# Chunked decay linear attention with gated output, then grouped mixture-of-experts

A Trainium2 kernel in raw Bass, and a series of changes to it. Each change is traced through the code, then its result is given.

The kernel handles two halves of the batch; each half runs a preparation phase, an attention loop over `KV` groups and `ROWS` rows, and an expert loop over `SLICES` weight slices. Sync streams weights in pieces through the two slots of `stage`; the scalar engine rounds operands to a high part, the Pool or vector engine forms the low remainder, and the tensor engine multiplies such split operands with three matmuls in `mm3`. Vector code rotates, weighs, gates and adds results into `acc`, with the normalisation and output projection of one attention step carried out during the next. Explicit semaphores order everything: `wait` names a count within the current step, `before` the same count one step earlier. `end_phase` drains the compute engines and holds them on `phase` between phases.

## The inputs

The reference program's inputs, by name, type and shape:

~~~text
L0_attn_hidden_states: float32 [4, 512, 512]
L0_attn_Wq: float32 [4096, 512]
L0_attn_Wk: float32 [1024, 512]
L0_attn_Wv: float32 [1024, 512]
L0_attn_Wo: float32 [512, 4096]
L0_attn_Wg: float32 [4096, 512]
L0_attn_Win: float32 [32, 512]
L0_attn_dt_bias: float32 [32]
L0_attn_A_log_bias: float32 [32]
L0_attn_gnorm_w: float32 [128]
L0_ffn_router_w: float32 [512, 16]
L0_ffn_router_b: float32 [16]
L0_ffn_router_bias: float32 [16]
L0_ffn_ew1: float32 [16, 512, 128]
L0_ffn_eb1: float32 [16, 128]
L0_ffn_ew2: float32 [16, 512, 128]
L0_ffn_eb2: float32 [16, 128]
L0_ffn_ew3: float32 [16, 128, 512]
L0_ffn_eb3: float32 [16, 512]
L0_ffn_sw1: float32 [512, 256]
L0_ffn_sb1: float32 [256]
L0_ffn_sw2: float32 [512, 256]
L0_ffn_sb2: float32 [256]
L0_ffn_sw3: float32 [256, 512]
L0_ffn_sb3: float32 [512]
~~~

## The kernel

This version passes the check below. Parts that the changes do not touch are left out, as marked.

~~~python
from contextlib import ExitStack
import numpy as np
import concourse.bass as bass
from concourse import mybir
F32 = mybir.dt.float32
F32R = mybir.dt.float32r
ALU = mybir.AluOpType
ACT = mybir.ActivationFunctionType
AX = mybir.AxisListType
P = 128
HID = 512
KC = HID // P
H, KV, D = 32, 8, 128
HG = H // KV
B, L = 4, 512
NCH = L // P
HALVES = 2
ROWS = B // HALVES
NT = ROWS * NCH
TOK = NT * P
E, GROUPS = 16, 4
EG = E // GROUPS
SLICES = E + 2
RMS_EPS = 1e-5
LN_EPS = 1e-5
MASKED = -1e30
LW = H + E
STEPS = KV * ROWS
ATT_PIECES = 6 + 14 * KV
FFN_PIECES = 4 * (SLICES + 1)
HALF_PIECES = ATT_PIECES + FFN_PIECES
PW = 3 * 512 // 4
BLOCKS = ROWS * SLICES
CONSTS = 16
CONST_DMAS = 9
def build(nc, x, wq, wg, wkv, wo, wlog, dtb, alog, gnw, rb, rbias, w123, b1, b2, b3, cos, sin, gdram, out):
    ctx = ExitStack()
    with ctx:
        def sb(name, shape, dt=F32):
            return ctx.enter_context(nc.sbuf_tensor(name, shape, dt))
        def pb(name):
            return ctx.enter_context(nc.psum_tensor(name, [P, 512], F32))
# ... lines 43 to 118 left out
        def small(i):
            o = NT * LW + i * NH8
            return gflat[:, o:o + NH8].rearrange("p (t n) -> p t n", t=NT)
# ... lines 122 to 127 left out
        def route(o, n):
            return rflat[:, KC * LW + o:KC * LW + o + NT * n].rearrange("p (t n) -> p t n", t=NT)
# ... lines 130 to 134 left out
        PJ = [pb("PJ0"), pb("PJ1")]
        SC, TR, YI, YE, CS, OU = [pb(n) for n in ("SC", "TR", "YI", "YE", "CS", "OU")]
        STEP_N = {}
        def step_sem(name, n):
            s_ = ctx.enter_context(nc.semaphore(name))
            STEP_N[name] = (s_, n)
            return s_
        def sem(name):
            return ctx.enter_context(nc.semaphore(name))
# ... lines 144 to 150 left out
        LAGGED = {"oproj", "rsln", "rms", "zhi", "z", "accd", "zlo"}
        S = {k: sem("s_" + k) for k in per_step}
# ... lines 153 to 198 left out
        def value(name, s, half, k):
            n = per_step[name]
            if name in LAGGED:
                s = s + half
            return n * (s + 1) + k
        class At:
            def __init__(self, eng, s, half):
                self.eng, self.s, self.half = eng, s, half
            def wait(self, name, k):
                self.put(S[name], value(name, self.s, self.half, k))
            def before(self, name, k):
                self.put(S[name], value(name, self.s, self.half, k - per_step[name]))
            def put(self, semaphore, count):
                if self.eng is nc.sync:
                    hold(self.eng, semaphore, count)
                else:
                    self.eng.wait_ge(semaphore, count)
        def piece_base(half):
            return half * HALF_PIECES
        NPH = 3
        def hold(eng, semaphore, count):
            eng.wait_ge(semaphore, count)
            eng.sem_inc(passed, 1)
        def end_phase(eng, half, k):
            eng.drain().then_inc(phase, 1)
            hold(eng, phase, half * (4 * NPH) + 4 * (k + 2))
        def wkvflat(t, j):
            return t[:, 2 * j:2 * j + 2, :].rearrange("p a b -> p (a b)")
        HH, HL = [vwh, sth], [vwl, stl]
        FW = [(wqfh, wqfl), (wgfh, wgfl)]
        def z_lo(pool, at, c):
            at.wait("zhi", c + 1)
            nc.gpsimd.tensor_tensor(zl[:], yb[:, c, :], zh[:].bitcast(F32), ALU.subtract).then_inc(S["zlo"], 1)
        block = ctx.enter_context(nc.Block())
        @block.sync
        def _(sp):
# ... lines 235 to 243 left out
            for dst, src in ((cosb[:], cos), (sinb[:], sin), (dtbb[:], dtb.partition_broadcast(P)),
                             (nA[:], alog.partition_broadcast(P)), (rbb[:], rb.partition_broadcast(P)),
                             (rbiasb[:], rbias.partition_broadcast(P)), (gn[:], gnw), (b1t[:], b1), (b2t[:], b2)):
                sp.dma_start(dst, src).then_inc(const_in, 16)
            def piece(half, n, src):
                hold(sp, wsplit_lo, piece_base(half) + n[0] + 1)
                sp.dma_start(stage[:, n[1], 0:src.shape[-1]], src).then_inc(stg[n[1]], 16)
            with sp.Fori(0, HALVES) as half:
                hold(sp, out_done, (half + 1) * 32)
                xv = x[bass.ds(half, 1), :, :, :].rearrange("o t p n -> p (o t) n")
                for j in range(2):
                    sp.dma_start(acc[:, 4 * j:4 * j + 4, :], xv[:, 4 * j:4 * j + 4, :]).then_inc(x_in[j], 16)
                hold(sp, phase, half * (4 * NPH) + 4)
                sp.wait_ge(const_made, CONSTS)
                sp.dma_start(wlraw, wlog).then_inc(wl_in, 16)
                sp.dma_start(b3t, b3).then_inc(b3_in, 16)
                for j in range(2):
                    piece(half, (j, j % 2), wkv[0, j])
                for j in range(4):
                    piece(half, (2 + j, j % 2), wq[0, j])
                for a in range(2):
                    hold(sp, gt_copied, half * 2 + a + 1)
                    for t in range(4):
                        sp.dma_start(gdram[bass.ds(half, 1), :, 4 * a + t, :].rearrange("o h i -> (o h) i"),
                                     gT[t * H:(t + 1) * H, a, :]).then_inc(g_out, 16)
                hold(sp, g_out, (half + 1) * (16 * 8))
                hold(sp, phase, half * (4 * NPH) + 8)
                with sp.Fori(0, KV) as kv:
                    kvn = (kv + 1) % KV
                    for b in range(ROWS):
                        s = half * STEPS + kv * ROWS + b
                        at = At(sp, s, half)
                        def gload(c):
                            if c < 2:
                                at.before("expg", c + 2)
                                at.before("gmask", c + 3)
                            elif c == 2:
                                at.wait("gmask", 1)
                            else:
                                at.wait("expg", 1)
                                at.wait("gmask", 2)
                            src = gdram[bass.ds(half, 1), bass.ds(kv * HG, HG), b * NCH + c, :]
                            src = src.rearrange("o h i -> (o h) i").partition_broadcast(P)
                            sp.dma_start(gbc[:, c % 2, :].rearrange("p (h i) -> p h i", h=HG), src).then_inc(
                                gb_in[c % 2], 16)
                        def att_piece(j, src):
                            piece(half, (6 + kv * 14 + j, j % 2), src)
                        def row(w, k, j):
                            return w[bass.ds(k, 1), j].rearrange("o p n -> (o p) n")
# ... lines 293 to 302 left out
                            gload(3)
                        else:
                            gload(0)
                            gload(1)
                            att_piece(6, row(wo, kv, 2))
                            att_piece(7, row(wo, kv, 3))
                            gload(2)
                            att_piece(8, row(wkv, kvn, 0))
                            att_piece(9, row(wkv, kvn, 1))
                            gload(3)
                            att_piece(10, row(wq, kvn, 0))
                            att_piece(11, row(wq, kvn, 1))
                            att_piece(12, row(wq, kvn, 2))
                            att_piece(13, row(wq, kvn, 3))
                def ffn_pieces(e, n0):
                    for i in range(4):
                        piece(half, (ATT_PIECES + n0 + i, i % 2),
                              w123[bass.ds(e, 1), :, i * PW:(i + 1) * PW].rearrange("o p n -> (o p) n"))
                ffn_pieces(0, 0)
                with sp.Fori(0, SLICES // 2) as ep:
                    for j in range(2):
                        ffn_pieces((ep * 2 + j + 1) % SLICES, ep * 8 + 4 * j + 4)
                hold(sp, phase, half * (4 * NPH) + 16)
                ov = out[bass.ds(half, 1), :, :, :].rearrange("o t p n -> p (o t) n")
                for j in range(2):
                    sp.dma_start(ov[:, 4 * j:4 * j + 4, :], acc[:, 4 * j:4 * j + 4, :]).then_inc(out_done, 16)
            sp.wait_ge(out_done, (HALVES + 1) * 32)
        @block.gpsimd
        def _(pool):
            g = nc.gpsimd
            made = [0]
            def link(ins):
                made[0] += 1
                ins.then_inc(const_made, 1)
                pool.wait_ge(const_made, made[0])
            for t, v in ((ones, 1.0), (ident, 0.0), (upper, 1.0), (amask, 0.0), (before, 1.0), (lneps, LN_EPS),
                         (rmseps, RMS_EPS), (one, 1.0), (gate18, 1.0), (rs, 1.0)):
# ... lines 340 to 350 left out
            def split_lo(half, n, hi_out, lo_out):
                pool.wait_ge(wsplit_hi, piece_base(half) + n[0] + 1)
                g.tensor_tensor(lo_out, stage[:, n[1], 0:lo_out.shape[-1]], hi_out.bitcast(F32), ALU.subtract).then_inc(wsplit_lo, 1)
            with pool.Fori(0, HALVES) as half:
                for j in range(2):
# ... lines 356 to 359 left out
                with pool.Fori(0, KV) as kv:
                    for b in range(ROWS):
                        s = half * STEPS + kv * ROWS + b
                        at = At(pool, s, half)
                        def w_lo(j, hi_out, lo_out):
                            split_lo(half, (6 + kv * 14 + j, j % 2), hi_out, lo_out)
                        def gmasked(c):
                            pool.wait_ge(gb_in[c % 2], (s * 2 + c // 2 + 1) * 16)
                            if c < 2:
                                at.before("wlo", c + 3)
                            else:
                                at.wait("wlo", c - 1)
                            g.tensor_tensor(gm[:, c % 2, :].rearrange("p (h i) -> p h i", h=HG),
                                            gbc[:, c % 2, :].rearrange("p (h i) -> p h i", h=HG),
                                            amask[:].unsqueeze(1).broadcast_to([P, HG, P]),
                                            ALU.add).then_inc(S["gmask"], 1)
                        def rope_lo(i, hi, lo):
                            at.wait("ropehi", i + 1)
                            g.tensor_tensor(lo, t2[:, (5 * b + i) % 2, :], hi.bitcast(F32),
                                            ALU.subtract).then_inc(S["ropelo"], 1)
                        gmasked(0)
                        rope_lo(0, kh[:], kl[:])
                        z_lo(pool, at, 0)
                        at.wait("vhi", 1)
                        g.tensor_tensor(vl[:], vf[:], vh[:].bitcast(F32), ALU.subtract).then_inc(S["vlo"], 1)
                        for j in range(4):
                            rope_lo(j + 1, qh[:, j, :], ql[:, j, :])
                            if j == 0:
                                gmasked(1)
                            else:
                                for i in ((0, 1), (2, 3), ())[j - 1]:
                                    if b == 0:
                                        w_lo(i, wgh[:, i, :], wgl[:, i, :])
                                    else:
                                        w_lo(4 + i, woh[:, i, :], wol[:, i, :])
                        for c in range(NCH - 1):
                            z_lo(pool, at, c + 1)
                            if b == 1:
                                for j in (2 * c, 2 * c + 1):
                                    if j < 2:
                                        w_lo(8 + j, wkvflat(wkvh, j), wkvflat(wkvl, j))
                                    else:
                                        w_lo(8 + j, wqh[:, j - 2, :], wql[:, j - 2, :])
                            if c < 2:
                                gmasked(c + 2)
                at = At(pool, half * STEPS + STEPS, half)
                for c in range(NCH):
                    z_lo(pool, at, c)
                end_phase(pool, half, 1)
                def ffn_lo(j, n0):
                    for i in range(4):
                        o = slice(i * PW, (i + 1) * PW)
                        split_lo(half, (ATT_PIECES + n0 + i, i % 2), FW[j][0][:, o], FW[j][1][:, o])
                ffn_lo(0, 0)
                with pool.Fori(0, SLICES // 2) as ep:
                    for j in range(2):
                        for blk in range(2):
                            f = half * BLOCKS + ep * 4 + 2 * j + blk
                            pool.wait_ge(f_hi, f + 1)
                            g.tensor_tensor(HL[blk][:], gm[:, blk, :], HH[blk][:].bitcast(F32),
                                            ALU.subtract).then_inc(f_lo, 1)
                            if blk == 0:
                                ffn_lo(1 - j, ep * 8 + 4 * j + 4)
                end_phase(pool, half, 2)
        @block.scalar
        def _(act):
            a = nc.scalar
            def split_hi(half, n, hi_out, scale=None):
                act.wait_ge(stg[n[1]], ((piece_base(half) + n[0] - n[1]) // 2 + 1) * 16)
                if scale is not None:
                    src = stage[:, n[1], 0:hi_out.shape[-1]]
                    a.activation(src, src, ACT.Copy, scale=scale[0]).then_inc(wscaled, 1)
                    act.wait_ge(wscaled, scale[1])
                a.activation(hi_out, stage[:, n[1], 0:hi_out.shape[-1]], ACT.Copy).then_inc(wsplit_hi, 1)
            act.wait_ge(const_in, 16 * CONST_DMAS)
            act.wait_ge(const_made, CONSTS)
            a.activation(gn[:], gn[:], ACT.Copy, scale=0.5).then_inc(aseq, 1)
            a.activation(b1t[:], b1t[:], ACT.Copy, scale=0.5).then_inc(aseq, 1)
            a.activation(nA[:], nA[:], ACT.Exp).then_inc(aseq, 1)
            act.wait_ge(aseq, 3)
            with act.Fori(0, HALVES) as half:
# ... lines 441 to 454 left out
                act.wait_ge(to_act, half * 4 + 2)
                a.activation(ee, ee, ACT.Exp, scale=-1.0).then_inc(to_dve, 1)
                act.wait_ge(to_act, half * 4 + 3)
                a.activation(ll, uu, ACT.Ln).then_inc(to_dve, 1)
# ... lines 459 to 461 left out
                end_phase(act, half, 0)
                def rms_batch(at, half):
                    at.before("ssqc", 4)
                    a.activation(rs[:], rs[:], ACT.Ln, scale=1.0 / D, bias=rmseps[:, 0:1]).then_inc(S["rsln"], 1)
                    at.wait("rsln", 1)
                    a.activation(rs[:], rs[:], ACT.Exp, scale=-0.5).then_inc(S["rms"], 1)
                def z_hi(at, c):
                    at.wait("z", c + 1)
                    if c == 0:
                        at.before("oproj", 4)
                    else:
                        at.wait("oproj", c)
                    a.activation(zh[:], yb[:, c, :], ACT.Copy).then_inc(S["zhi"], 1)
                with act.Fori(0, KV) as kv:
                    for b in range(ROWS):
                        s = half * STEPS + kv * ROWS + b
                        at = At(act, s, half)
                        def w_hi(j, hi_out, scale=None):
                            split_hi(half, (6 + kv * 14 + j, j % 2), hi_out, scale)
                        def head(kind, c, h):
                            return hcoef[:, b, kind, c, h:h + 1]
                        def rope_hi(i, hi):
                            at.wait("rope", i + 1)
                            a.activation(hi, t2[:, (5 * b + i) % 2, :], ACT.Copy).then_inc(S["ropehi"], 1)
                        def decay(c):
                            at.wait("gmask", c + 1)
                            for h in range(HG):
                                gv = gm[:, c % 2, h * P:(h + 1) * P]
                                ins = a.activation(gv, gv, ACT.Exp, bias=head(0, c, h))
                            ins.then_inc(S["dec"], 1)
                        def exp_g(c):
                            at.wait("zlo", c + 1)
                            a.activation(yb[:, c, :], gbc[:, c % 2, :], ACT.Exp).then_inc(S["expg"], 1)
                        def vw_hi(c):
                            if c:
                                at.wait("cstate", c)
                            else:
                                at.wait("vhi", 1)
                            for h in range(HG):
                                ins = a.activation(vwh[:, h * P:(h + 1) * P], vf[:, c * P:(c + 1) * P], ACT.Copy,
                                                   scale=head(2, c, h))
                            ins.then_inc(S["vwhi"], 1)
                        def weight_hi(i):
                            if b == 0:
                                w_hi(i, wgh[:, i, :])
                            else:
                                w_hi(4 + i, woh[:, i, :], (gn[:, 0:1], (half * KV + kv) * HG + i + 1))
                        def silu_gate(c):
                            at.wait("proj", 7 + c)
                            if c == 0:
                                at.before("u", 4)
                            a.activation(gate[:, c, :], PJ[c % 2][:], ACT.Tanh, scale=0.5).then_inc(S["tanh"], 1)
                        rms_batch(at, half)
                        at.wait("proj", 2)
                        a.activation(y2[:], PJ[1][:], ACT.Copy).then_inc(S["vraw"], 1)
                        rope_hi(0, kh[:])
                        z_hi(at, 0)
                        at.wait("tr", 1)
                        a.activation(vf[:], TR[:], ACT.Copy)
                        a.activation(vh[:], TR[:], ACT.Copy).then_inc(S["vhi"], 1)
                        rope_hi(1, qh[:, 0, :])
                        at.wait("coef", 1)
                        vw_hi(0)
                        at.wait("tr", 2)
                        a.activation(knh[:], TR[:, 0:3 * P].rearrange("p (a b) -> p a b", a=3),
                                     ACT.Copy).then_inc(S["knhi"], 1)
                        rope_hi(2, qh[:, 1, :])
                        weight_hi(0)
                        weight_hi(1)
                        decay(0)
                        rope_hi(3, qh[:, 2, :])
                        weight_hi(2)
                        weight_hi(3)
                        rope_hi(4, qh[:, 3, :])
                        silu_gate(0)
                        for c in range(NCH):
                            at.wait("wsc", c + 1)
                            if c:
                                at.wait("yintra", c)
                            a.activation(wfh[:], gm[:, c % 2, :], ACT.Copy).then_inc(S["whi"], 1)
                            if c < 3:
                                z_hi(at, c + 1)
                                at.wait("stt", c + 1)
                                if c:
                                    at.wait("yinter", c)
                                a.activation(sth[:], st[:], ACT.Copy).then_inc(S["sthi"], 1)
                                if b == 1:
                                    for j in (2 * c, 2 * c + 1):
                                        w_hi(8 + j, wkvflat(wkvh, j) if j < 2 else wqh[:, j - 2, :])
                                if c < 2:
                                    vw_hi(c + 1)
# ... lines 553 to 567 left out
                def ffn_hi(j, n0):
                    for i in range(4):
                        split_hi(half, (ATT_PIECES + n0 + i, i % 2), FW[j][0][:, i * PW:(i + 1) * PW])
                ffn_hi(0, 0)
                with act.Fori(0, SLICES // 2) as ep:
                    for j in range(2):
                        for blk in range(2):
# ... lines 575 to 580 left out
                            a.activation(t2[:, blk, :], up[:], ACT.Identity, scale=0.5, bias=bias)
                            a.activation(gm[:, blk, :], up[:], ACT.Tanh, scale=0.5, bias=bias).then_inc(f_act, 1)
                            act.wait_ge(f_mul, f + 3)
                            act.wait_ge(f_down, (f + half) * 4 + 4)
                            a.activation(HH[blk][:], gm[:, blk, :], ACT.Copy).then_inc(f_hi, 1)
                            if blk == 0:
                                act.wait_ge(f_down, (f + half) * 4 + 8)
                                ffn_hi(1 - j, ep * 8 + 4 * j + 4)
                end_phase(act, half, 2)
        @block.tensor
        def _(pe):
            def mm3(out_, a_hi, a_lo, b_hi, b_lo, first, last):
                nc.tensor.matmul(out_, a_hi, b_hi, start=first, stop=False)
                nc.tensor.matmul(out_, a_hi, b_lo, start=False, stop=False)
                return nc.tensor.matmul(out_, a_lo, b_hi, start=False, stop=last)
            pe.wait_ge(const_made, CONSTS)
            pe.wait_ge(const_in, 16 * CONST_DMAS)
            with pe.Fori(0, HALVES) as half:
# ... lines 599 to 624 left out
                for t in range(NT):
# ... lines 626 to 629 left out
                    if t:
                        pe.wait_ge(b3_added, half * NT + t)
                    nc.tensor.matmul(PJ[0][:], gateT, b3t, start=True, stop=True).then_inc(b3_done, 1)
                end_phase(pe, half, 0)
                def out_proj(at, c, row):
                    at.wait("zlo", c + 1)
                    if c == 0:
                        at.before("accd", 4)
                    else:
                        at.wait("accd", c)
                    for h in range(HG):
                        hs = slice(h * P, (h + 1) * P)
                        ins = mm3(OU[:], zh[:, hs], zl[:, hs], woh[:, h, :], wol[:, h, :], h == 0, h == HG - 1)
                    ins.then_inc(S["oproj"], 1)
                with pe.Fori(0, KV) as kv:
                    for b in range(ROWS):
# ... lines 646 to 648 left out
                        def weights(n):
                            pe.wait_ge(wsplit_lo, piece_base(half) + kv * 14 + 6 + n + 2)
                        def project(bank, wh_, wl_):
                            for k in range(KC):
                                ins = mm3(PJ[bank][:], wh_[k], wl_[k], xnh[:, k, rows], xnl[:, k, rows], k == 0,
                                          k == KC - 1)
                            ins.then_inc(S["proj"], 1)
                        def proj_q(j):
                            hs = slice(j * P, (j + 1) * P)
                            project(j % 2, [wqh[:, k, hs] for k in range(KC)], [wql[:, k, hs] for k in range(KC)])
                        def proj_g(j):
                            hs = slice(j * P, (j + 1) * P)
                            project(j % 2, [wgh[:, k, hs] for k in range(KC)], [wgl[:, k, hs] for k in range(KC)])
                        def scores(c):
                            if c == 0:
                                at.before("wsc", 4)
                            else:
                                at.wait("wsc", c)
                            cs = slice(c * P, (c + 1) * P)
                            mm3(SC[:].rearrange("p (h i) -> p h i", h=HG), kh[:, cs], kl[:, cs], qh[:, :, cs],
                                ql[:, :, cs], True, True).then_inc(S["score"], 1)
                        def chunk_state(c):
                            at.wait("vwlo", c + 1)
                            if c == 0:
                                at.before("stt", 3)
                            else:
                                at.wait("stt", c)
                            mm3(CS[:], knh[:, c, :], knl[:, c, :], vwh[:], vwl[:], True, True).then_inc(S["cstate"], 1)
                        def inter(c):
                            at.wait("stlo", c)
                            if c == 1:
                                at.before("yt", 3)
                            else:
                                at.wait("yt", c - 1)
                            cs = slice(c * P, (c + 1) * P)
                            for h in range(HG):
                                hs = slice(h * P, (h + 1) * P)
                                ins = mm3(YE[:, hs], sth[:, hs], stl[:, hs], qh[:, h, cs], ql[:, h, cs], True, True)
                            ins.then_inc(S["yinter"], 1)
                        def intra(c):
                            at.wait("wlo", c + 1)
                            if c == 0:
                                at.wait("vlo", 1)
                                at.before("y", 4)
                            else:
                                at.wait("y", c)
                            cs = slice(c * P, (c + 1) * P)
                            mm3(YI[:], vh[:, cs], vl[:, cs], wfh[:], wfl[:], True, True).then_inc(S["yintra"], 1)
                        def squares(c):
                            at.wait("ysq", c + 1)
                            if c:
                                at.wait("ssqc", c)
                            nc.tensor.matmul(TR[:], ones[:], y2[:], start=True, stop=True).then_inc(S["ssq"], 1)
# ... lines 702 to 761 left out
                def down(f, blk, j):
                    pe.wait_ge(f_lo, f + 2)
                    for t, bank in enumerate((SC, YI, YE, OU)):
                        ts = slice(t * P, (t + 1) * P)
                        pe.wait_ge(f_acc, (f + half) * 4 + t + 1)
                        mm3(bank[:], HH[blk][:, ts], HL[blk][:, ts], FW[j][0][:, 1024:1536], FW[j][1][:, 1024:1536],
                            True, True).then_inc(f_down, 1)
# ... lines 769 to 785 left out
        def _(dve):
            v = nc.vector
            PRO = 64
            dve.wait_ge(const_made, CONSTS)
            dve.wait_ge(const_in, 16 * CONST_DMAS)
            with dve.Fori(0, HALVES) as half:
                n = [0]
                def link(ins):
                    n[0] += 1
                    ins.then_inc(dseq, 1)
                    dve.wait_ge(dseq, half * PRO + n[0])
# ... lines 797 to 807 left out
                def normalise(t):
                    if t >= 2:
                        dve.wait_ge(xt_tr, half * NT + t - 1)
                    v.tensor_scalar(t2[:, t % 2, :], acc[:, t, :], mv[:, t, 0:1], rstd[:, t:t + 1], ALU.subtract,
                                    ALU.mult).then_inc(xt_made, 1)
# ... lines 813 to 823 left out
                def bc(ap, shape, axis):
                    return ap.unsqueeze(axis).broadcast_to(shape)
# ... lines 826 to 854 left out
                for i in range(2):
                    if i == 0:
                        dve.wait_ge(gtr, half + 1)
                    v.tensor_copy(gT[:, i, :], YE[:, i * P:(i + 1) * P]).then_inc(gt_copied, 1)
                link(v.tensor_reduce(sum1[:, :, 0], sm, AX.X, ALU.add))
# ... lines 860 to 862 left out
                def ranks(out_, vals, m, t0, nt):
                    w = nt * m * m
                    gt = yflat[:, 0:w].rearrange("p (t a b) -> p t a b", t=nt, a=m)
                    eq = yflat[:, 1024:1024 + w].rearrange("p (t a b) -> p t a b", t=nt, a=m)
                    vt = vals[:, t0:t0 + nt, :]
                    shape = [P, nt, m, m]
                    link(v.tensor_tensor(gt, bc(vt, shape, 2), bc(vt, shape, 3), ALU.is_gt))
                    link(v.tensor_tensor(eq, bc(vt, shape, 2), bc(vt, shape, 3), ALU.is_equal))
                    link(v.tensor_tensor(eq, eq, bc(before[:, 0:m, 0:m], shape, 1), ALU.mult))
                    link(v.tensor_tensor(gt, gt, eq, ALU.add))
                    link(v.tensor_reduce(out_[:, t0:t0 + nt, :], gt, AX.X, ALU.add))
# ... lines 874 to 881 left out
                ranks(rk, mk, E, 4, 4)
                v.scalar_tensor_tensor(gate18[:, :, 1:E + 1], rk, 2.0, sc_, ALU.is_lt, ALU.mult).then_inc(gate_made, 1)
                dve.wait_ge(to_dve, half * 5 + 5)
                v.tensor_tensor(wdec, wdec, dt, ALU.mult)
                for t in range(NT):
                    dve.wait_ge(gate_tr, half * NT + t + 1)
                    if t:
                        dve.wait_ge(b3_done, half * NT + t)
                    v.tensor_copy(gateT, OU[0:E + 1, 0:P]).then_inc(gateT_made, 1)
                    dve.wait_ge(b3_done, half * NT + t + 1)
                    v.tensor_tensor(acc[:, t, :], acc[:, t, :], PJ[0][:], ALU.add).then_inc(b3_added, 1)
                v.memset(yb[:], 0.0)
                v.memset(rs[:], 1.0)
                assert n[0] <= PRO
                dve.sem_inc(dseq, PRO - n[0])
                end_phase(dve, half, 0)
                def late_z(at, c):
                    at.wait("rms", 1)
                    at.before("u", c + 1)
                    v.tensor_tensor(yb[:, c, :], yb[:, c, :], rs[:, c, :], ALU.mult).then_inc(S["z"], 1)
                def late_acc(at, c, row):
                    at.wait("oproj", c + 1)
                    tile = acc[:, row * NCH + c, :]
                    v.tensor_tensor(tile, tile, OU[:], ALU.add).then_inc(S["accd"], 1)
                with dve.Fori(0, KV) as kv:
                    for b in range(ROWS):
                        s = half * STEPS + kv * ROWS + b
                        at = At(dve, s, half)
                        def head(kind, c, h):
                            return hcoef[:, b, kind, c, h:h + 1]
                        def rope(i, bank):
                            slot = (5 * b + i) % 2
                            at.wait("proj", (1, 3, 4, 5, 6)[i])
                            if i < 2:
                                at.before("ropelo", 4 + i)
# ... lines 917 to 927 left out
                            v.tensor_tensor(t2[hd:D, slot, :], PJ[bank][0:hd, :], sinb[hd:D, :],
                                            ALU.mult).then_inc(S["roperd"], 1)
                            at.wait("roperd", i + 1)
                            v.tensor_tensor(t2[:, slot, :], t1[:], t2[:, slot, :], ALU.add).then_inc(S["rope"], 1)
                        def weigh(c):
                            at.wait("score", c + 1)
                            at.wait("dec", c + 1)
                            for h in range(HG):
                                hs = slice(h * P, (h + 1) * P)
                                ins = v.scalar_tensor_tensor(gm[:, c % 2, hs], SC[:, hs], head(1, c, h),
                                                             gm[:, c % 2, hs], ALU.mult, ALU.mult)
                            ins.then_inc(S["wsc"], 1)
                        def vw_lo(c):
                            at.wait("vwhi", c + 1)
                            for h in range(HG):
                                hs = slice(h * P, (h + 1) * P)
                                ins = v.scalar_tensor_tensor(vwl[:, hs], vf[:, c * P:(c + 1) * P], head(2, c, h),
                                                             vwh[:, hs].bitcast(F32), ALU.mult, ALU.subtract)
                            ins.then_inc(S["vwlo"], 1)
                        v.tensor_copy(hcoef[:, b], coef[:, :, b * NCH:(b + 1) * NCH, bass.ds(kv * HG, HG)]).then_inc(
                            S["coef"], 1)
                        at.wait("coef", 1)
                        def gated(c):
                            at.wait("tanh", c + 1)
                            v.scalar_tensor_tensor(gate[:, c, :], gate[:, c, :], 1.0, PJ[c % 2][:], ALU.add,
                                                   ALU.mult).then_inc(S["gated"], 1)
                        rope(0, 0)
                        late_z(at, 0)
# ... lines 956 to 959 left out
                        v.tensor_tensor(knl[:], TR[:, 0:3 * P].rearrange("p (a b) -> p a b", a=3),
                                        knh[:].bitcast(F32), ALU.subtract).then_inc(S["knlo"], 1)
                        rope(3, 0)
                        rope(4, 1)
                        gated(0)
                        weigh(0)
                        for c in range(NCH):
                            late_acc(at, c, 1 - b)
                            if c < 3:
                                late_z(at, c + 1)
                            at.wait("whi", c + 1)
                            v.tensor_tensor(wfl[:], gm[:, c % 2, :], wfh[:].bitcast(F32),
                                            ALU.subtract).then_inc(S["wlo"], 1)
                            if c < 3:
                                at.wait("cstate", c + 1)
                                if c == 0:
                                    v.tensor_copy(st[:], CS[:]).then_inc(S["stt"], 1)
                                else:
                                    at.wait("sthi", c)
                                    at.wait("stt", c)
                                    for h in range(HG):
                                        hs = slice(h * P, (h + 1) * P)
                                        ins = v.scalar_tensor_tensor(st[:, hs], st[:, hs], head(3, c, h),
                                                                     CS[:, hs], ALU.mult, ALU.add)
                                    ins.then_inc(S["stt"], 1)
                            if c:
                                at.wait("yinter", c)
                                at.wait("expg", c)
                                v.tensor_tensor(yb[:, c, :], YE[:], yb[:, c, :], ALU.mult).then_inc(S["yt"], 1)
                            if c < 3:
                                at.wait("sthi", c + 1)
                                v.tensor_tensor(stl[:], st[:], sth[:].bitcast(F32), ALU.subtract).then_inc(
                                    S["stlo"], 1)
                                if c < 2:
                                    vw_lo(c + 1)
                                gated(c + 1)
                            at.wait("yintra", c + 1)
                            if c:
                                at.wait("yt", c)
                                v.tensor_tensor(yb[:, c, :], YI[:], yb[:, c, :], ALU.add).then_inc(S["y"], 1)
                            else:
                                at.wait("zlo", 1)
                                v.tensor_copy(yb[:, 0, :], YI[:]).then_inc(S["y"], 1)
                            if c < 3:
                                weigh(c + 1)
                        for c in range(NCH):
                            at.wait("ysq", c + 1)
                            if c == 0:
                                at.wait("gated", 4)
                            yv = yb[:, c, :].rearrange("p (h i) -> p h i", h=HG)
                            v.tensor_tensor(yv, yv, gate[:, :, c * P:(c + 1) * P], ALU.mult).then_inc(S["u"], 1)
                at = At(dve, half * STEPS + STEPS, half)
                for c in range(NCH):
                    late_z(at, c)
                for c in range(NCH):
                    late_acc(at, c, 1)
                end_phase(dve, half, 1)
                def add_down(f, blk, col):
                    for t, bank in enumerate((SC, YI, YE, OU)):
                        dve.wait_ge(f_down, (f + half) * 4 + t + 5)
                        tile = acc[:, blk * NCH + t, :]
                        v.scalar_tensor_tensor(tile, bank[:], gate18[:, blk * NCH + t, bass.ds(col, 1)], tile,
                                               ALU.mult, ALU.add).then_inc(f_acc, 1)
                with dve.Fori(0, SLICES // 2) as ep:
                    v.tensor_copy(fb1[:], b1t[:, bass.ds(ep * 2, 2)]).then_inc(f_bias, 1)
                    for j in range(2):
                        for blk in range(2):
                            f = half * BLOCKS + ep * 4 + 2 * j + blk
                            e = ep * 2 + j
                            gv = gm[:, blk, :]
                            dve.wait_ge(f_act, f + 1)
                            v.scalar_tensor_tensor(gv, gv, 1.0, t2[:, blk, :], ALU.add, ALU.mult).then_inc(f_silu, 1)
                            dve.wait_ge(f_silu, f + 1)
                            v.scalar_tensor_tensor(gv, [PJ[1], CS][blk][:], b2t[:, bass.ds(e, 1)], gv, ALU.add,
                                                   ALU.mult).then_inc(f_mul, 1)
                            add_down(f, 1 - blk, e + 1 if blk else e)
                add_down((half + 1) * BLOCKS, 1, SLICES)
                end_phase(dve, half, 2)
_OUT = (HALVES, NT, P, HID)
def kernel(**inputs):
# ... lines 1040 to 1044 left out
    def by_group(w, n):
        return w.reshape(KV, n, KC, P).transpose(0, 2, 3, 1)
# ... lines 1047 to 1049 left out
    def up(we, ws):
        w = np.concatenate([we, ws.reshape(HID, 2, P).transpose(1, 0, 2)])
        return w.reshape(SLICES, KC, P, P).transpose(0, 2, 1, 3).reshape(SLICES, P, HID)
# ... lines 1053 to 1071 left out
    for name, w in arrays.items():
        w = np.ascontiguousarray(w)
        feed[f"in_{name}"] = w
        args[name] = nc.dram_tensor(f"in_{name}", w.shape, mybir.dt.from_np(w.dtype), kind="ExternalInput").ap()
    args["gdram"] = nc.dram_tensor("decay_exponents", (HALVES, H, NT, P), F32, kind="Internal").ap()
    args["out"] = nc.dram_tensor("out", _OUT, F32, kind="ExternalOutput").ap()
# ... lines 1078 to 1081 left out
~~~

## The check

Each version is built for the chip and then run in the instruction-level simulator with its race detector on. The run must end, and the outputs must be finite and agree with the reference within bounds. A version can fail by a data race (a PSUM bank conflict among them), a semaphore race, a deadlock, NaN or inf, wrong values, a read of memory that it has not written, or a refusal by the build. The simulator fills memory that was never written with NaN and refuses most reads of bytes that still belong to an earlier tile.

## Change 1, to the kernel above

~~~diff
--- before.py
+++ after.py
@@ -322,11 +322,11 @@
                 with sp.Fori(0, SLICES // 2) as ep:
                     for j in range(2):
                         ffn_pieces((ep * 2 + j + 1) % SLICES, ep * 8 + 4 * j + 4)
-                hold(sp, phase, half * (4 * NPH) + 16)
+                hold(sp, phase, half * (4 * NPH) + 12)
                 ov = out[bass.ds(half, 1), :, :, :].rearrange("o t p n -> p (o t) n")
                 for j in range(2):
                     sp.dma_start(ov[:, 4 * j:4 * j + 4, :], acc[:, 4 * j:4 * j + 4, :]).then_inc(out_done, 16)
-            sp.wait_ge(out_done, (HALVES + 1) * 32)
+            sp.wait_ge(out_done, HALVES * 32)
         @block.gpsimd
         def _(pool):
             g = nc.gpsimd
@@ -378,30 +378,27 @@
                             g.tensor_tensor(lo, t2[:, (5 * b + i) % 2, :], hi.bitcast(F32),
                                             ALU.subtract).then_inc(S["ropelo"], 1)
                         gmasked(0)
+                        gmasked(1)
                         rope_lo(0, kh[:], kl[:])
-                        z_lo(pool, at, 0)
-                        at.wait("vhi", 1)
-                        g.tensor_tensor(vl[:], vf[:], vh[:].bitcast(F32), ALU.subtract).then_inc(S["vlo"], 1)
                         for j in range(4):
+                            if j == 1:
+                                at.wait("vhi", 1)
+                                g.tensor_tensor(vl[:], vf[:], vh[:].bitcast(F32), ALU.subtract).then_inc(S["vlo"], 1)
                             rope_lo(j + 1, qh[:, j, :], ql[:, j, :])
-                            if j == 0:
-                                gmasked(1)
-                            else:
-                                for i in ((0, 1), (2, 3), ())[j - 1]:
-                                    if b == 0:
-                                        w_lo(i, wgh[:, i, :], wgl[:, i, :])
-                                    else:
-                                        w_lo(4 + i, woh[:, i, :], wol[:, i, :])
-                        for c in range(NCH - 1):
-                            z_lo(pool, at, c + 1)
-                            if b == 1:
+                            if b == 0:
+                                w_lo(j, wgh[:, j, :], wgl[:, j, :])
+                            else:
+                                w_lo(4 + j, woh[:, j, :], wol[:, j, :])
+                        for c in range(NCH):
+                            z_lo(pool, at, c)
+                            if c < 2:
+                                gmasked(c + 2)
+                            if b == 1 and c < 3:
                                 for j in (2 * c, 2 * c + 1):
                                     if j < 2:
                                         w_lo(8 + j, wkvflat(wkvh, j), wkvflat(wkvl, j))
                                     else:
                                         w_lo(8 + j, wqh[:, j - 2, :], wql[:, j - 2, :])
-                            if c < 2:
-                                gmasked(c + 2)
                 at = At(pool, half * STEPS + STEPS, half)
                 for c in range(NCH):
                     z_lo(pool, at, c)
@@ -511,6 +508,12 @@
                             if c == 0:
                                 at.before("u", 4)
                             a.activation(gate[:, c, :], PJ[c % 2][:], ACT.Tanh, scale=0.5).then_inc(S["tanh"], 1)
+                        if b == 0:
+                            at.before("proj", 10)
+                        else:
+                            at.before("oproj", 4)
+                        weight_hi(0)
+                        weight_hi(1)
                         rms_batch(at, half)
                         at.wait("proj", 2)
                         a.activation(y2[:], PJ[1][:], ACT.Copy).then_inc(S["vraw"], 1)
@@ -525,13 +528,11 @@
                         at.wait("tr", 2)
                         a.activation(knh[:], TR[:, 0:3 * P].rearrange("p (a b) -> p a b", a=3),
                                      ACT.Copy).then_inc(S["knhi"], 1)
+                        weight_hi(2)
                         rope_hi(2, qh[:, 1, :])
-                        weight_hi(0)
-                        weight_hi(1)
+                        weight_hi(3)
                         decay(0)
                         rope_hi(3, qh[:, 2, :])
-                        weight_hi(2)
-                        weight_hi(3)
                         rope_hi(4, qh[:, 3, :])
                         silu_gate(0)
                         for c in range(NCH):
~~~

The change lowers the `phase` count before the `out` store and the final `out_done` count, moves `weight_hi` earlier behind `proj` and `oproj` waits, and reorders Pool's `gmasked`, `z_lo`, `vl` and `w_lo` work. Two things are to be checked: whether `acc` holds every `add_down` result when the store reads it, and whether the last `out_done` wait covers the final half's stores.

`end_phase` adds one to `phase` per engine and holds at `half * (4 * NPH) + 4 * (k + 2)`: +12 for `k` = 1, +16 for `k` = 2. The store's hold at +12 is thus the count that admits the engines to the expert loop. In half 0, SP's last other waits are the `wsplit_lo` holds for expert pieces up to 75, the last raised by Pool's `ffn_lo(0, 72)` at `f` = 34. ACT feeds those splits once `f_mul` is posted and `f_down` reaches 34 * 4 + 8, the count `add_down` itself awaits at `t` = 3, so products exist, not sums. DVE posts `f_mul` and only then starts `add_down(34, 1, 17)` with `acc[:, 4, :]`. The `j` = 1 store reads `acc[:, 4:8, :]` unordered with that write.

`hold(sp, out_done, (half + 1) * 32)` asks 32 in half 0 before any store, so 32 are there beforehand. Four stores add 64, making 96. `HALVES * 32` = 64 is met by half 0's stores and leaves half 1's uncovered, a second fault. That line stands after the loop, so the race on `acc` in half 0 comes first.

Verdict: it fails with a data race.

Result: the version failed with a data race.

~~~text
RaceCondition: Single-core race (core 0)
READ(acc) without proper synchronization with prior op WRITE(acc) which is DVE instruction #1750, but this READ is only synchronized with DVE instructions through #1749. The current op is SDMA packets on HWDGE queue of SP (qSPDynamicHW) engines 0,1,2,3,4,5,6,7,8,9,10,11,12,13,14,15 (#280 on engine 0).
Prior Instruction I-4529 : DVE TensorScalarPtr out=[dt.float32@acc_set+2048:[[4096, 128], [1, 512]]] in=[dt.float32@SC_set:[[512, 128], [1, 512]], dt.float32@gate18_set:R[DVE_tmp_4534][[152, 128], [1, 1]], dt.float32@acc_set+2048:[[4096, 128], [1, 512]]] op0=AluOpType.mult reverse0=False op1=AluOpType.add reverse1=False apply_transpose=False is_tensor_scalar_addr=False is_scalar_tensor_tensor=True is_tensor_tensor_scan=False negate_second_output=False  update:S[f_acc]++1
[cut]
~~~

## Change 2, to the kernel above

~~~diff
--- before.py
+++ after.py
@@ -377,7 +377,14 @@
                             at.wait("ropehi", i + 1)
                             g.tensor_tensor(lo, t2[:, (5 * b + i) % 2, :], hi.bitcast(F32),
                                             ALU.subtract).then_inc(S["ropelo"], 1)
+                        def weight_lo(i):
+                            if b == 0:
+                                w_lo(i, wgh[:, i, :], wgl[:, i, :])
+                            else:
+                                w_lo(4 + i, woh[:, i, :], wol[:, i, :])
                         gmasked(0)
+                        weight_lo(0)
+                        weight_lo(1)
                         rope_lo(0, kh[:], kl[:])
                         z_lo(pool, at, 0)
                         at.wait("vhi", 1)
@@ -386,12 +393,8 @@
                             rope_lo(j + 1, qh[:, j, :], ql[:, j, :])
                             if j == 0:
                                 gmasked(1)
-                            else:
-                                for i in ((0, 1), (2, 3), ())[j - 1]:
-                                    if b == 0:
-                                        w_lo(i, wgh[:, i, :], wgl[:, i, :])
-                                    else:
-                                        w_lo(4 + i, woh[:, i, :], wol[:, i, :])
+                                weight_lo(2)
+                                weight_lo(3)
                         for c in range(NCH - 1):
                             z_lo(pool, at, c + 1)
                             if b == 1:
@@ -511,6 +514,12 @@
                             if c == 0:
                                 at.before("u", 4)
                             a.activation(gate[:, c, :], PJ[c % 2][:], ACT.Tanh, scale=0.5).then_inc(S["tanh"], 1)
+                        if b == 0:
+                            at.before("proj", 10)
+                        else:
+                            at.before("oproj", 4)
+                        weight_hi(0)
+                        weight_hi(1)
                         rms_batch(at, half)
                         at.wait("proj", 2)
                         a.activation(y2[:], PJ[1][:], ACT.Copy).then_inc(S["vraw"], 1)
@@ -525,13 +534,11 @@
                         at.wait("tr", 2)
                         a.activation(knh[:], TR[:, 0:3 * P].rearrange("p (a b) -> p a b", a=3),
                                      ACT.Copy).then_inc(S["knhi"], 1)
+                        weight_hi(2)
                         rope_hi(2, qh[:, 1, :])
-                        weight_hi(0)
-                        weight_hi(1)
+                        weight_hi(3)
                         decay(0)
                         rope_hi(3, qh[:, 2, :])
-                        weight_hi(2)
-                        weight_hi(3)
                         rope_hi(4, qh[:, 3, :])
                         silu_gate(0)
                         for c in range(NCH):
~~~

The change starts `weight_hi(0)` and `weight_hi(1)` at the head of the scalar step behind new `proj` or `oproj` waits, and moves the matching `w_lo` calls earlier on Pool. Two things are to be checked: whether those waits cover the last matmul reads of `wgh`, `wgl`, `woh` and `wol`, and whether the new `weight_lo` and `rope_lo` order forms no cycle with `weight_hi` and `rope_hi`.

`before(name, k)` at step `s` equals `wait(name, k)` at step `s - 1`. `proj` 10 is what `silu_gate(3)` awaits through `7 + c`: the fourth gate product, posted by its last matmul, and the Trainium skill's TensorE page says matmuls complete in program order. A `b == 0` step follows the `b == 1` step of the preceding `kv`, the last user of its `wgh` and `wgl`. At `b == 1`, `oproj` 4 belongs to the `b == 0` step, where `late_acc(at, c, 1 - b)` adds the preceding group's row 1, the last use of the old `woh` and `wol`. Pool's low writes follow `wsplit_hi`, hence the same waits.

`weight_lo(0)` and `weight_lo(1)` need `gmasked(0)` and the two `weight_hi` calls heading ACT's step. A piece's own hold names only lower-numbered splits, and the two `gload` calls printed ahead of pieces 6 and 7 wait on the preceding step. `weight_lo(3)` needs `weight_hi(3)`, behind `rope_hi(2)`; that needs `rope(2)`, whose `t2` slot `rope_lo(0)` already released. `rope_lo(2)` comes next, and `weight_hi(3)` precedes `rope_hi(3)` on ACT. Every wait points at earlier work, so no circle closes.

Verdict: it passes the check.

Result: the version passed the check.

## Change 3, to the kernel above

~~~diff
--- before.py
+++ after.py
@@ -519,28 +519,34 @@
                         at.wait("tr", 1)
                         a.activation(vf[:], TR[:], ACT.Copy)
                         a.activation(vh[:], TR[:], ACT.Copy).then_inc(S["vhi"], 1)
-                        rope_hi(1, qh[:, 0, :])
-                        at.wait("coef", 1)
-                        vw_hi(0)
+                        rms_batch(at, half)
                         at.wait("tr", 2)
                         a.activation(knh[:], TR[:, 0:3 * P].rearrange("p (a b) -> p a b", a=3),
                                      ACT.Copy).then_inc(S["knhi"], 1)
-                        rope_hi(2, qh[:, 1, :])
-                        weight_hi(0)
-                        weight_hi(1)
+                        for j in range(1, 4):
+                            rope_hi(j + 1, qh[:, j, :])
+                            for i in ((0, 1) if j == 1 else (j,)):
+                                if b == 0:
+                                    w_hi(i, wgh[:, i, :])
+                                else:
+                                    w_hi(4 + i, woh[:, i, :], (gn[:, 0:1], (half * KV + kv) * HG + i + 1))
+                        at.wait("coef", 1)
                         decay(0)
-                        rope_hi(3, qh[:, 2, :])
-                        weight_hi(2)
-                        weight_hi(3)
-                        rope_hi(4, qh[:, 3, :])
-                        silu_gate(0)
+                        vw_hi(0)
+                        z_hi(at, 0)
                         for c in range(NCH):
+                            if c:
+                                z_hi(at, c)
                             at.wait("wsc", c + 1)
                             if c:
                                 at.wait("yintra", c)
                             a.activation(wfh[:], gm[:, c % 2, :], ACT.Copy).then_inc(S["whi"], 1)
+                            at.wait("proj", 7 + c)
+                            at.before("u", 4)
+                            a.activation(gate[:, c, :], PJ[c % 2][:], ACT.Tanh, scale=0.5).then_inc(S["tanh"], 1)
+                            if c:
+                                exp_g(c)
                             if c < 3:
-                                z_hi(at, c + 1)
                                 at.wait("stt", c + 1)
                                 if c:
                                     at.wait("yinter", c)
~~~

The change rearranges the scalar engine's attention step, placing an `rms_batch` after `vh`, looping `rope_hi` with `w_hi`, and putting `z_hi`, tanh and `exp_g` calls in the chunk loop. Two things are to be checked: whether `rsln`, `rms`, `zhi`, `tanh`, `expg` and `ropehi` each rise `per_step` times per step, and whether `qh[:, 0, :]` is written before `rope_lo` and `scores` read it.

ACT's step already calls `rms_batch(at, half)` ahead of `vraw`, and the diff calls it again after `vh`. Each call writes `rs` with Ln, posts `rsln`, executes `at.wait("rsln", 1)` and reads `rs` with Exp. `value` depends on the name, `s`, `half` and `k`, so both calls wait for one number, which the first Ln already supplied. The second Exp passes on that old count and reads `rs` with no wait on the second Ln's write just before it. The Trainium skill's VectorE page says the flush between two instructions of one engine does not make a read-after-write safe and that AWS's compiler treats it as needing a semaphore. The race lies on `rs` in the first step. `zhi` is miscounted too: `z_hi(at, 0)` now runs twice.

`range(1, 4)` yields `rope_hi(2)` to `rope_hi(4)`, and `rope_hi(1, qh[:, 0, :])` is gone. `ropehi` rises four times while `rope_lo(4, ...)` waits for five, and `rope_lo(1, ...)` would read a `qh[:, 0, :]` this step never wrote. Its second `ropehi` comes from `rope_hi(2)`, behind the second Exp on ACT, so `rs` is met first.

Verdict: it fails with a data race.

Result: the version failed with a data race.

~~~text
RaceCondition: Single-core race (core 0)
READ(rs) without proper synchronization with prior op WRITE(rs) which is Activation instruction #32, but this READ is only synchronized with Activation instructions through #27.
Prior Instruction I-1348 : ACT Activation wait:S[s_ssqc]>=R[Activation_tmp_1309] out=[dt.float32@rs_set:[[2048, 128], [1, 2048]]] in=[dt.float32@rs_set:[[2048, 128], [1, 2048]], dt.float32@rmseps_set:[[1, 128], [1, 1]], 0.0078125, 0] func=ActivationFunctionType.Ln  update:S[s_rsln]++1
Current Instruction I-1350 : ACT Activation wait:S[s_rsln]>=R[Activation_tmp_1315] out=[dt.float32@rs_set:[[2048, 128], [1, 2048]]] in=[dt.float32@rs_set:[[2048, 128], [1, 2048]], 0, -0.5, 0] func=ActivationFunctionType.Exp  update:S[s_rms]++1
~~~

## Change 4, to the kernel above

~~~diff
--- before.py
+++ after.py
@@ -970,6 +970,9 @@
                             at.wait("whi", c + 1)
                             v.tensor_tensor(wfl[:], gm[:, c % 2, :], wfh[:].bitcast(F32),
                                             ALU.subtract).then_inc(S["wlo"], 1)
+                            at.wait("tanh", c + 1)
+                            v.scalar_tensor_tensor(gate[:, c, :], gate[:, c, :], 1.0, PJ[c % 2][:], ALU.add,
+                                                   ALU.mult).then_inc(S["gated"], 1)
                             if c < 3:
                                 at.wait("cstate", c + 1)
                                 if c == 0:
@@ -990,9 +993,9 @@
                                 at.wait("sthi", c + 1)
                                 v.tensor_tensor(stl[:], st[:], sth[:].bitcast(F32), ALU.subtract).then_inc(
                                     S["stlo"], 1)
+                                weigh(c + 1)
                                 if c < 2:
                                     vw_lo(c + 1)
-                                gated(c + 1)
                             at.wait("yintra", c + 1)
                             if c:
                                 at.wait("yt", c)
@@ -1001,7 +1004,8 @@
                                 at.wait("zlo", 1)
                                 v.tensor_copy(yb[:, 0, :], YI[:]).then_inc(S["y"], 1)
                             if c < 3:
-                                weigh(c + 1)
+                                late_z(at, c + 1)
+                            late_acc(at, c, 1 - b)
                         for c in range(NCH):
                             at.wait("ysq", c + 1)
                             if c == 0:
@@ -1016,7 +1020,7 @@
                 end_phase(dve, half, 1)
                 def add_down(f, blk, col):
                     for t, bank in enumerate((SC, YI, YE, OU)):
-                        dve.wait_ge(f_down, (f + half) * 4 + t + 5)
+                        dve.wait_ge(f_down, (f + half) * 4 + t + 1)
                         tile = acc[:, blk * NCH + t, :]
                         v.scalar_tensor_tensor(tile, bank[:], gate18[:, blk * NCH + t, bass.ds(col, 1)], tile,
                                                ALU.mult, ALU.add).then_inc(f_acc, 1)
~~~

The change adds gating after `wlo` and `late_z` and `late_acc` calls at the chunk's end, moves `weigh(c + 1)` earlier, drops `gated(c + 1)`, and lowers the `f_down` count in `add_down`. Two things are to be checked: whether `gate`, `yb` and `acc` take each update once per chunk with `gated`, `z` and `accd` matching `per_step`, and whether `add_down` reads each bank after its `down` matmul.

DVE's chunk loop keeps `late_acc(at, c, 1 - b)` and `late_z(at, c + 1)` at its head, and the diff appends both at its end. At `c` = 0 the first `late_z(at, 1)` posts `z` 2; `z_hi` then posts `zhi` 2 and `z_lo` posts `zlo` 2. `exp_g(1)` waits for `zlo` 2 and overwrites `yb[:, 1, :]` with the exponential, which DVE collects only at `c` = 1 under `at.wait("expg", c)`. The appended `late_z(at, 1)` waits for `rms` 1 and the preceding step's `u` 2, both met already. Its read of `yb[:, 1, :]` is unordered with ACT's write: a data race in the first step. `accd` also rises eight times and `gated` five, each against four before, spoiling `acc` and `gate`.

`down` posts four `f_down` counts per block. The new threshold `(f + half) * 4 + t + 1` equals the old one for `f - 1`, so `add_down` may read a bank before its new product. That second fault lies behind `end_phase(dve, half, 1)`, so the race on `yb` comes first.

Verdict: it fails with a data race.

Result: the version failed with a data race.

~~~text
RaceCondition: Single-core race (core 0)
READ(yb) without proper synchronization with prior op WRITE(yb) which is Activation instruction #62, but this READ is only synchronized with Activation instructions through #60.
Prior Instruction I-1471 : ACT Activation wait:S[s_zlo]>=R[Activation_tmp_1443] out=[dt.float32@yb_set+512:[[2048, 128], [1, 512]]] in=[dt.float32@gbc_set+512:[[1024, 128], [1, 512]], 0, 1, 0] func=ActivationFunctionType.Exp  update:S[s_expg]++1
Current Instruction I-3989 : DVE TensorTensor wait:S[s_u]>=R[DVE_tmp_3957] out=[dt.float32@yb_set+512:[[2048, 128], [1, 512]]] in=[dt.float32@yb_set+512:[[2048, 128], [1, 512]], dt.float32@rs_set+512:[[2048, 128], [1, 512]]] op=AluOpType.mult  update:S[s_z]++1
~~~
